# A change to a kernel

A Trainium2 kernel in Tile for eight cores. Each change is traced through the code before it is run; then its result is given, and at the end why.

## The inputs

From the reference program:

~~~python
kernel_name = 'mk_xattn_seq_d1_seqx_r4_2646a0'
~~~

The reference program's inputs, by name, type and shape, before any split over the cores:

~~~text
x: bfloat16 [2, 1024, 256]
ctx_1024: bfloat16 [2, 77, 256]
L0_xattn_sa_wq: bfloat16 [256, 256]
L0_xattn_sa_bq: bfloat16 [256]
L0_xattn_sa_wk: bfloat16 [256, 256]
L0_xattn_sa_bk: bfloat16 [256]
L0_xattn_sa_wv: bfloat16 [256, 256]
L0_xattn_sa_bv: bfloat16 [256]
L0_xattn_sa_wo: bfloat16 [256, 256]
L0_xattn_sa_bo: bfloat16 [256]
L0_xattn_ca_wq: bfloat16 [256, 256]
L0_xattn_ca_bq: bfloat16 [256]
L0_xattn_ca_wk: bfloat16 [256, 256]
L0_xattn_ca_bk: bfloat16 [256]
L0_xattn_ca_wv: bfloat16 [256, 256]
L0_xattn_ca_bv: bfloat16 [256]
L0_xattn_ca_wo: bfloat16 [256, 256]
L0_xattn_ca_bo: bfloat16 [256]
L0_xattn_ln1_g: bfloat16 [256]
L0_xattn_ln1_b: bfloat16 [256]
L0_xattn_ln2_g: bfloat16 [256]
L0_xattn_ln2_b: bfloat16 [256]
L0_xattn_ln3_g: bfloat16 [256]
L0_xattn_ln3_b: bfloat16 [256]
L0_xattn_router_w: bfloat16 [256, 8]
L0_xattn_router_b: bfloat16 [8]
L0_xattn_e_w1: bfloat16 [8, 256, 1024]
L0_xattn_e_b1: bfloat16 [8, 1024]
L0_xattn_e_w2: bfloat16 [8, 1024, 256]
L0_xattn_e_b2: bfloat16 [8, 256]
~~~

## The kernel

This version passes the check below. Lines that stand in the diff are not repeated here, as marked.

~~~python
import numpy as np
import ml_dtypes
import concourse.bass as bass
import concourse.tile as tile
from concourse import mybir
BF = mybir.dt.bfloat16
F32 = mybir.dt.float32
U32 = mybir.dt.uint32
AF = mybir.ActivationFunctionType
ALU = mybir.AluOpType
D, H, HD, FF, E = 256, 16, 16, 1024, 8
SK = 77
CAP = 64
NEG = -1.0e30
def input_shard_spec():
    return {
        "x": ("core_a", None, None),
        "ctx_1024": ("core_a", None, None),
    }
def _tables():
    p = np.arange(128)
    cols = {}
    cols["i32"] = (p[:, None] == np.arange(32)[None, :]).astype(np.float32)
    cols["tri"] = (p[:, None] < p[None, :]).astype(np.float32) + 128.0 * np.eye(128)
    cols["iota"] = np.tile(128 + np.arange(CAP)[None, :], (128, 1))
    ind = np.zeros((128, 8, CAP))
    for f in range(8):
        ind[f, f, :] = 1.0
    cols["ind"] = ind.reshape(128, 8 * CAP)
    cols["mask8"] = np.where(p[:, None] // 16 == np.arange(8)[None, :], 0.25, 0.0)
    off, parts, o = {}, [], 0
    for k, v in cols.items():
        off[k] = (o, o + v.shape[1])
        o += v.shape[1]
        parts.append(v)
    tab = np.concatenate(parts, axis=1).astype(ml_dtypes.bfloat16)
    k = np.arange(128)
    msk = np.stack(
        [
            np.where((p[:, None] < 32) & (k[None, :] > 4 * p[:, None] + r), NEG, 0.0)
            for r in range(4)
        ]
    ).astype(ml_dtypes.bfloat16)
    return tab, off, msk, np.eye(128).astype(ml_dtypes.bfloat16)
def kernel(tc, ins, outs):
    nc = tc.nc
    I = {k.replace("L0_xattn_", ""): v[tuple(slice(None) for _ in v.shape)] for k, v in ins.items()}
    out = outs[0][:, :, :]
    tab_np, off, msk_np, id_np = _tables()
# ... lines 50 to 67 stand in the diff
        r_pe = nc.tensor.partition_id() % 4
# ... lines 69 to 82 stand in the diff
            i = CN.index(name)
            with nc.allow_non_contiguous_dma(reason="small bias columns"):
                eng.dma_start(out=cols[:, 2 * i : 2 * i + 2], in_=I[name].rearrange("(k p) -> p k", p=128))
# ... lines 86 to 157 stand in the diff
        wu = pbig()
        for i in range(6):
            nc.tensor.matmul(wu[:, i % 2, :], zer[:, 0:128], zer[:], start=True, stop=True)
        xT = S([128, 2, 1024], name="xT")
# ... lines 162 to 232 stand in the diff
            on = S([128, H, HD], name="on" + nm)
# ... lines 234 to 259 stand in the diff
            z = S([128, D], name="z" + nm)
# ... lines 261 to 272 stand in the diff
            xn = S([128, D], name="xn" + nm)
            nc.gpsimd.tensor_tensor(xn[:], xg[:], b, ALU.add)
            return xn
        def cross(t, zT):
            nm = f"c{t}"
            q2 = S([128, 2, 128], name="q2" + nm)
            ps = psm([128, 2, 128])
            for m in range(2):
                for k in range(2):
# ... lines 282 to 287 stand in the diff
                for a in range(8):
                    nc.tensor.matmul(Sp[0:SK, a // 4, (a % 4) * 128 : (a % 4 + 1) * 128], K2[:, m, a, :], q2[:, m, :], start=True, stop=True)
# ... lines 290 to 300 stand in the diff
            for k in range(2):
                nc.tensor.matmul(ps[:], zT[:, k, :], F["rw"][:, k, :], start=(k == 0), stop=(k == 1))
            lg = S([128, E], F32, name="lg" + nm)
            nc.vector.tensor_tensor(lg[:], ps[:], F["rb"][:], ALU.add)
            mx = S([128, E], F32, name="mx" + nm)
# ... lines 306 to 311 stand in the diff
            for h in range(2):
# ... lines 313 to 318 stand in the diff
                cs = slice(256 * h, 256 * h + 256)
                for k in range(2):
# ... lines 321 to 330 stand in the diff
            nc.vector.tensor_scalar(den[:], th[:], -1.0, 1.0, ALU.mult, ALU.add)
            rd = S([128, E], F32, name="rd" + nm)
# ... lines 333 to 390 stand in the diff
                cc.remote_dma_broadcast_einops(ev[:], yo[:], remote_sem=recv, repeat="R p f -> S p R f")
# ... lines 392 to 464 stand in the diff
~~~

## The check

Each version is built for the chip and then run in the instruction-level simulator with its race detector on. The run must end, and the outputs must be finite and agree with the reference within bounds. A version can fail by a data race, a semaphore race, a deadlock, NaN or inf, wrong values, a read of memory that it has not written, or a refusal by the build. The simulator fills memory that was never written with NaN and refuses most reads of bytes that still belong to an earlier tile. Tile gives a tile its slot at its first write; tiles of one tag take their slots in the order in which the code first writes them, while other ready work may be reordered; a deadlock over slots is found when the kernel is built.

## Change 1, to the kernel above

~~~diff
--- before.py
+++ after.py
@@ -50,18 +50,21 @@
     tab_d = nc.inline_tensor(tab_np, name="ctab")
     msk_d = nc.inline_tensor(msk_np, name="cmask")
     id_d = nc.inline_tensor(id_np, name="cident")
+    ET = mybir.EngineType
     psS_cm = tc.psum_pool(name="psS", bufs=2)
     with (
         tc.sbuf_pool(name="sb", bufs=1) as sb,
         tc.psum_pool(name="psC", bufs=1) as psC,
+        tc.manual_schedule(engines={ET.PE, ET.Activation, ET.DVE, ET.Pool, ET.SP}),
     ):
         psS = psS_cm.__enter__()
-        def S(shape, dt=BF, name=None):
-            return sb.tile(shape, dt, name=name, tag=name)
+        st, F, W, R = {}, {}, {}, {}
+        def S(shape, dt=BF, name=None, bufs=None):
+            return sb.tile(shape, dt, name=name, tag=name, bufs=bufs)
         def pbig(dt=F32, shape=(128, 2, 512)):
             return psS.tile(list(shape), dt, name="big", tag="big")
-        def pcb():
-            return psC.tile([128, 2, 512], F32, name="cb", tag="cb")
+        def pcb(dt=F32, shape=(128, 2, 512)):
+            return psC.tile(list(shape), dt, name="cb", tag="cb")
         def psm(shape, dt=F32):
             return psC.tile(shape, dt, name="sm", tag="sm")
         r_act = nc.scalar.partition_id() % 4
@@ -69,14 +72,14 @@
         x = I["x"][0]
         x_sb = S([128, 8, D], name="x_sb")
         xv = x.rearrange("(j p) d -> p j d", p=128)
+        identt = S([128, 128], name="ident")
+        ident = identt[:]
         nc.sync.dma_start(out=x_sb[:, 0:4, :], in_=xv[:, 0:4, :])
-        identt = S([128, 128], name="ident")
         nc.scalar.dma_start(out=identt[:], in_=id_d[:, :])
-        ident = identt[:]
         def loadw(eng, name):
             t = S([128, 2, D], name=name)
             eng.dma_start(out=t[:], in_=I[name].rearrange("(k p) n -> p k n", p=128))
-            return t
+            W[name] = t
         cols = S([128, 16], name="cols")
         CN = ["sa_bq", "sa_bk", "ca_bq", "ca_bk", "ln1_g", "ln1_b", "ln2_g", "ln2_b"]
         def loadcol(eng, name):
@@ -86,72 +89,74 @@
         def loadrow(eng, name, n=D):
             t = S([128, n], name=name + "_r")
             eng.dma_start(out=t[:], in_=I[name].unsqueeze(0).broadcast_to([128, n]))
-            return t
-        W, R = {}, {}
-        W["sa_wk"] = loadw(nc.sync, "sa_wk")
-        W["sa_wq"] = loadw(nc.scalar, "sa_wq")
+            R[name] = t
+        loadw(nc.scalar, "sa_wq")
+        loadw(nc.sync, "sa_wk")
+        loadcol(nc.gpsimd, "sa_bq")
         loadcol(nc.gpsimd, "sa_bk")
-        loadcol(nc.gpsimd, "sa_bq")
         tab = S([128, tab_np.shape[1]], name="tab")
-        nc.sync.dma_start(out=tab[:], in_=tab_d[:, :])
         def T(k):
             return tab[:, off[k][0] : off[k][1]]
+        zer = S([128, 512], name="zer")
+        nc.vector.memset(zer[:], 0.0)
+        dum = S([128, 1], F32, name="dum")
+        nc.scalar.activation(dum[:], zer[:, 0:1], AF.Exp)
+        nc.sync.dma_start(out=tab[:], in_=tab_d[:, :])
         mskt = S([128, 128], name="mskt")
         nc.scalar.dma_start(out=mskt[:], in_=msk_d[bass.ds(r_act, 1)][0])
-        W["sa_wv"] = loadw(nc.sync, "sa_wv")
-        R["sa_bv"] = loadrow(nc.gpsimd, "sa_bv")
         nc.sync.dma_start(out=x_sb[:, 4:8, :], in_=xv[:, 4:8, :])
+        loadw(nc.sync, "sa_wv")
+        loadrow(nc.gpsimd, "sa_bv")
         xq = S([128, 2, D], name="xq")
         xqv = x.rearrange("(t p r) d -> r p t d", r=4, t=2)
         nc.scalar.dma_start(out=xq[:], in_=xqv[bass.ds(r_act, 1)][0])
-        W["sa_wo"] = loadw(nc.sync, "sa_wo")
+        loadw(nc.sync, "sa_wo")
         ctx_sb = S([SK, D], name="ctx_sb")
         nc.sync.dma_start(out=ctx_sb[:], in_=I["ctx_1024"][0])
         for n in ["ca_wk", "ca_wv", "ca_wq", "ca_wo"]:
-            W[n] = loadw(nc.sync, n)
-        R["sa_bo"] = loadrow(nc.gpsimd, "sa_bo")
+            loadw(nc.sync, n)
+        V = S([128, 8, H, 17], name="V")
+        V2 = S([SK, H, 17], name="V2")
+        mhalf = S([128, 1], F32, name="mhalf")
+        nc.gpsimd.memset(mhalf[:], -0.5)
+        nc.gpsimd.memset(V[:, :, :, 16:17], 1.0)
+        nc.gpsimd.memset(V2[:, :, 16:17], 1.0)
+        loadrow(nc.gpsimd, "sa_bo")
         for n in ["ca_bk", "ca_bq", "ln1_g", "ln1_b", "ln2_g", "ln2_b"]:
             loadcol(nc.gpsimd, n)
         for n in ["ca_bv", "ln1_g", "ln1_b", "ca_bo", "ln2_g", "ln2_b", "ln3_g", "ln3_b"]:
-            R[n] = loadrow(nc.gpsimd, n)
+            loadrow(nc.gpsimd, n)
         rw = S([128, 2, E], name="rw")
         nc.sync.dma_start(out=rw[:], in_=I["router_w"].rearrange("(k p) n -> p k n", p=128))
-        R["router_b"] = loadrow(nc.sync, "router_b", E)
+        loadrow(nc.sync, "router_b", E)
+        b1s = S([64, 128], name="b1s")
+        nc.sync.dma_start(out=b1s[:], in_=I["e_b1"].rearrange("e (f p) -> (e f) p", p=128))
         w1, w2 = [], []
         for c in range(4):
             a = S([128, 2, 2, FF], name=f"w1_{c}")
             nc.sync.dma_start(out=a[:], in_=I["e_w1"][2 * c : 2 * c + 2].rearrange("e (k p) f -> p e k f", p=128))
             w1.append(a)
-        b1t = S([128, E, 128], name="b1t")
-        nc.vector.memset(b1t[:], 0.0)
-        nc.sync.dma_start(out=b1t[0:8, :, :], in_=I["e_b1"].rearrange("e (f p) -> f e p", p=128))
+        b2t = S([128, 4, D], name="b2t")
+        b2v = I["e_b2"].rearrange("(c h) d -> h c d", h=2)
+        for hh in range(2):
+            nc.sync.dma_start(out=b2t[64 * hh : 64 * hh + 64], in_=b2v[hh].unsqueeze(0).broadcast_to([64, 4, D]))
         for c in range(4):
             b = S([128, 2, 8, D], name=f"w2_{c}")
             nc.sync.dma_start(out=b[:], in_=I["e_w2"][2 * c : 2 * c + 2].rearrange("e (f p) d -> p e f d", p=128))
             w2.append(b)
-        b2t = S([128, 4, D], name="b2t")
-        b2v = I["e_b2"].rearrange("(c h) d -> h c d", h=2)
-        for hh in range(2):
-            nc.sync.dma_start(out=b2t[64 * hh : 64 * hh + 64], in_=b2v[hh].unsqueeze(0).broadcast_to([64, 4, D]))
-        zer = S([128, 512], name="zer")
-        nc.vector.memset(zer[:], 0.0)
-        mhalf = S([128, 1], F32, name="mhalf")
-        nc.gpsimd.memset(mhalf[:], -0.5)
-        V = S([128, 8, H, 17], name="V")
-        nc.gpsimd.memset(V[:, :, :, 16:17], 1.0)
-        V2 = S([SK, H, 17], name="V2")
-        nc.gpsimd.memset(V2[:, :, 16:17], 1.0)
         Pd = {}
-        for d in range(4):
+        for d in range(2):
             for m in range(2):
                 P = S([128, 8, 128], name=f"P{d}_{m}")
                 if d > 0:
-                    nc.gpsimd.memset(P[:, :, 0 : 32 * d], 0.0)
+                    nc.vector.memset(P[:, :, 0 : 32 * d], 0.0)
                 Pd[d, m] = P
+        for d in range(2, 4):
+            P = S([128, 16, 128], name=f"P{d}")
+            nc.vector.memset(P[:, :, 0 : 32 * d], 0.0)
+            Pd[d] = P
         colf = S([128, 16], F32, name="colf")
         mask8 = S([128, 8], F32, name="mask8")
-        nc.vector.tensor_copy(colf[:, 0:4], cols[:, 0:4])
-        nc.vector.tensor_copy(mask8[:], T("mask8"))
         def C(name, k):
             i = 2 * CN.index(name) + k
             return colf[:, i : i + 1]
@@ -162,71 +167,103 @@
         KT = S([128, 2, 1024], name="KT")
         QZ = S([128, 2, 2, 8, 128], name="QZ")
         Qs = S([128, 2, 2, 128], name="Qs")
-        bvb = R["sa_bv"][:].rearrange("p (h e) -> p h e", h=H)
-        def keys_half(hh):
-            ps = pbig(BF, (128, 2, 1024))
+        def x_transpose(hh, ps):
             for k in range(2):
                 for j in range(4):
                     nc.tensor.transpose(ps[:, k, j * 128 : (j + 1) * 128], x_sb[:, 4 * hh + j, k * 128 : (k + 1) * 128], ident)
+                sl = slice(hh * 512, hh * 512 + 512)
+                if k == 0 or hh == 1:
+                    nc.vector.tensor_copy(xT[:, k, sl], ps[:, k, 0:512])
+                else:
+                    nc.scalar.copy(xT[:, k, sl], ps[:, k, 0:512])
+        def key_mm(hh, m, pk):
             sl = slice(hh * 512, hh * 512 + 512)
-            nc.vector.tensor_copy(xT[:, 0, sl], ps[:, 0, 0:512])
-            nc.scalar.copy(xT[:, 1, sl], ps[:, 1, 0:512])
-            pk = pbig()
+            for k in range(2):
+                nc.tensor.matmul(pk[:, m, :], W["sa_wk"][:, k, m * 128 : (m + 1) * 128], xT[:, k, sl], start=(k == 0), stop=(k == 1))
+        def key_ev(hh, m, pk):
+            sl = slice(hh * 512, hh * 512 + 512)
+            if hh == 0:
+                nc.scalar.activation(KT[:, m, sl], pk[:, m, :], AF.Identity, bias=C("sa_bk", m))
+            else:
+                nc.vector.tensor_scalar(KT[:, m, sl], pk[:, m, :], C("sa_bk", m), None, ALU.add)
+        def query_mm(t):
+            ps = psm([128, 2, 128])
             for m in range(2):
                 for k in range(2):
-                    nc.tensor.matmul(pk[:, m, :], W["sa_wk"][:, k, m * 128 : (m + 1) * 128], xT[:, k, sl], start=(k == 0), stop=(k == 1))
-            for m in range(2):
-                nc.scalar.activation(KT[:, m, sl], pk[:, m, :], AF.Identity, bias=C("sa_bk", m))
-        def queries(t):
-            xTr = [xT[:, k, t * 512 : (t + 1) * 512].rearrange("p (q r) -> p r q", r=4)[:, bass.ds(r_pe, 1), :] for k in range(2)]
-            for m in range(2):
-                ps = psm([128, 1, 128])
-                for k in range(2):
-                    nc.tensor.matmul(ps[:], W["sa_wq"][:, k, m * 128 : (m + 1) * 128], xTr[k], start=(k == 0), stop=(k == 1))
-                nc.vector.tensor_scalar(Qs[:, m, t, :], ps[:, 0, :], C("sa_bq", m), None, ALU.add)
-                for a in range(8):
-                    nc.vector.tensor_scalar(QZ[:, m, t, a, :], Qs[:, m, t, :], mask8[:, a : a + 1], None, ALU.mult)
+                    xTr = xT[:, k, t * 512 : (t + 1) * 512].rearrange("p (q r) -> p r q", r=4)[:, bass.ds(r_pe, 1), :]
+                    nc.tensor.matmul(ps[:, m : m + 1, :], W["sa_wq"][:, k, m * 128 : (m + 1) * 128], xTr, start=(k == 0), stop=(k == 1))
+            return ps
+        def query_ev(t, m, ps):
+            nc.vector.tensor_scalar(Qs[:, m, t, :], ps[:, m, :], C("sa_bq", m), None, ALU.add)
+        def query_mask(t, m, eng):
+            for a in range(8):
+                if eng is nc.gpsimd:
+                    eng.tensor_scalar(QZ[:, m, t, a, :], Qs[:, m, t, :], mask8[:, a : a + 1], 1.0, ALU.mult, ALU.mult)
+                else:
+                    eng.tensor_scalar(QZ[:, m, t, a, :], Qs[:, m, t, :], mask8[:, a : a + 1], None, ALU.mult)
         def values(kb2):
             ps = pcb()
             for u in range(2):
                 kb = kb2 * 2 + u
                 for k in range(2):
                     nc.tensor.matmul(ps[:, u, 0:256], xT[:, k, kb * 128 : (kb + 1) * 128], W["sa_wv"][:, k, :], start=(k == 0), stop=(k == 1))
+            bvb = R["sa_bv"][:].rearrange("p (h e) -> p h e", h=H)
             for u in range(2):
                 nc.vector.tensor_tensor(V[:, kb2 * 2 + u, :, 0:16], ps[:, u, 0:256].rearrange("p (h e) -> p h e", h=H), bvb, ALU.add)
-        keys_half(0)
-        queries(0)
-        values(0)
-        values(1)
-        def attn(t, part):
-            if part == 0:
-                acc = psS.tile([128, H, 17], F32, name="acc", tag="acc", bufs=1)
-                nc.tensor.matmul(acc[:], zer[:, 0:128], zer[:, 0:272].rearrange("p (h e) -> p h e", h=H), start=True, stop=False, skip_group_check=True)
-                st["acc", t] = acc
-                kbs = range(0, 4)
-            else:
-                acc = st["acc", t]
-                kbs = range(4, 8)
+        def attn(t):
+            acc = psS.tile([128, H, 17], F32, name="acc", tag="acc", bufs=1)
+            st["acc", t] = acc
             nkb = 4 * t + 4
-            for kb in kbs:
+            groups = []
+            for kb in range(0, nkb):
                 d = kb - 4 * t
+                if d < 2:
+                    groups += [(kb, d, (0,)), (kb, d, (1,))]
+                else:
+                    groups.append((kb, d, (0, 1)))
+            if t == 1:
+                groups = [g for g in groups if g[0] < 4 and g[2] == (0,)] + [g for g in groups if g[0] < 4 and g[2] == (1,)] + groups[8:]
+            def scores(g):
+                kb, d, ms = g
                 n = 128 if d < 0 else 128 - 32 * d
-                for m in range(2):
-                    Sp = pbig()
+                Sp = pbig()
+                i32 = T("i32").unsqueeze(1)
+                if len(ms) == 1:
+                    m = ms[0]
                     for b in range(2):
                         o = Sp[:, b, 0 : 4 * n].rearrange("p (a q) -> p a q", a=4)
                         nc.tensor.matmul(o, KT[:, m, kb * 128 : (kb + 1) * 128], QZ[:, m, t, 4 * b : 4 * b + 4, 128 - n :], start=True, stop=(d < 0))
                         if d >= 0:
-                            i32 = T("i32").unsqueeze(1).broadcast_to([128, 4, 32])
-                            nc.tensor.matmul(o[:, :, 0:32], mskt[:], i32, start=False, stop=True)
+                            nc.tensor.matmul(o[:, :, 0:32], mskt[:], i32.broadcast_to([128, 4, 32]), start=False, stop=True)
+                    src = Sp[:, :, 0 : 4 * n].rearrange("p b (a q) -> p b a q", q=n)
                     P = Pd[d, m] if d >= 0 else S([128, 8, 128], name=f"Pf{kb % 2}_{m}")
-                    nc.scalar.activation(
-                        P[:, :, 128 - n :].rearrange("p (b a) q -> p b a q", b=2),
-                        Sp[:, :, 0 : 4 * n].rearrange("p b (a q) -> p b a q", q=n),
-                        AF.Exp,
-                    )
+                    dst = P[:, :, 128 - n :].rearrange("p (b a) q -> p b a q", b=2)
+                else:
+                    for m in ms:
+                        o = Sp[:, m, 0 : 8 * n].rearrange("p (a q) -> p a q", a=8)
+                        nc.tensor.matmul(o, KT[:, m, kb * 128 : (kb + 1) * 128], QZ[:, m, t, :, 128 - n :], start=True, stop=False)
+                        nc.tensor.matmul(o[:, :, 0:32], mskt[:], i32.broadcast_to([128, 8, 32]), start=False, stop=True)
+                    src = Sp[:, :, 0 : 8 * n].rearrange("p b (a q) -> p b a q", q=n)
+                    P = Pd[d]
+                    dst = P[:, :, 128 - n :].rearrange("p (b a) q -> p b a q", b=2)
+                nc.scalar.activation(dst, src, AF.Exp)
+                return P
+            def pv(g, P):
+                kb, d, ms = g
+                for i, m in enumerate(ms):
                     for a in range(8):
-                        nc.tensor.matmul(acc[:, m * 8 + a, :], P[:, a, :], V[:, kb, m * 8 + a, :], start=False, stop=(kb == nkb - 1), skip_group_check=True)
+                        nc.tensor.matmul(acc[:, m * 8 + a, :], P[:, i * 8 + a, :], V[:, kb, m * 8 + a, :], start=False, stop=(kb == nkb - 1), skip_group_check=True)
+            def cost(g):
+                n = 128 if g[1] < 0 else 128 - 32 * g[1]
+                return (8 * len(g[2]) * n + 61) / 1200.0 + 0.01
+            Ps = [scores(groups[0]), scores(groups[1])]
+            nc.tensor.matmul(acc[:], zer[:, 0:128], zer[:, 0:272].rearrange("p (h e) -> p h e", h=H), start=True, stop=False, skip_group_check=True)
+            yield cost(groups[0]) + 0.3
+            for i, g in enumerate(groups):
+                if i + 2 < len(groups):
+                    Ps.append(scores(groups[i + 2]))
+                pv(g, Ps[i])
+                yield cost(groups[min(i + 1, len(groups) - 1)])
         def norm_proj(acc, wo, res, nm):
             rs = S([128, H], F32, name="rs" + nm)
             nc.vector.reciprocal(rs[:], acc[:, :, 16])
@@ -234,26 +271,26 @@
             for k in range(2):
                 hs = slice(8 * k, 8 * k + 8)
                 nc.vector.tensor_tensor(on[:, hs, :], acc[:, hs, 0:16], rs[:, hs].unsqueeze(2).broadcast_to([128, 8, HD]), ALU.mult)
+            yield 0.9
             ps = psm([128, 2, 128], BF)
             onf = on[:].rearrange("p h e -> p (h e)")
             for k in range(2):
                 nc.tensor.transpose(ps[:, k, :], onf[:, k * 128 : (k + 1) * 128], ident)
             oT = S([128, 2, 128], name="oT" + nm)
             nc.vector.tensor_copy(oT[:], ps[:])
+            yield 0.7
             pw = psm([128, D])
             nc.tensor.matmul(pw[:], ident, res, start=True, stop=False)
             for k in range(2):
                 nc.tensor.matmul(pw[:], oT[:, k, :], wo[:, k, :], start=False, stop=(k == 1))
-            return pw
+            st["pw"] = pw
         def ln_stats(y, nm):
-            st = S([128, 6], F32, name="st" + nm)
-            nc.vector.bn_stats(st[:], y)
+            s6 = S([128, 6], F32, name="st" + nm)
+            nc.vector.bn_stats(s6[:], y)
             mv = S([128, 2], F32, name="mv" + nm)
-            nc.vector.bn_aggr(mv[:], st[:])
-            ve = S([128, 1], F32, name="ve" + nm)
-            nc.vector.tensor_scalar(ve[:], mv[:, 1:2], 1e-5, None, ALU.add)
+            nc.vector.bn_aggr(mv[:], s6[:])
             rstd = S([128, 1], F32, name="rstd" + nm)
-            nc.gpsimd.tensor_tensor(rstd[:], ve[:], mhalf[:], ALU.pow)
+            nc.gpsimd.tensor_scalar(rstd[:], mv[:, 1:2], 1e-5, -0.5, ALU.add, ALU.pow)
             return mv, rstd
         def ln_z(y, nm):
             mv, rstd = ln_stats(y[:], nm)
@@ -261,12 +298,13 @@
             for k in range(2):
                 ks = slice(k * 128, k * 128 + 128)
                 nc.vector.tensor_scalar(z[:, ks], y[:, ks], mv[:, 0:1], rstd[:], ALU.subtract, ALU.mult)
+            yield 2.9
             ps = psm([128, 2, 128], BF)
             for k in range(2):
                 nc.tensor.transpose(ps[:, k, :], z[:, k * 128 : (k + 1) * 128], ident)
             zT = S([128, 2, 128], name="zT" + nm)
             nc.vector.tensor_copy(zT[:], ps[:])
-            return z, zT
+            st["z"] = (z, zT)
         def affine(z, g, b, nm):
             xg = S([128, D], F32, name="xg" + nm)
             nc.gpsimd.tensor_tensor(xg[:], z[:], R[g][:], ALU.mult)
@@ -282,6 +320,7 @@
                     nc.tensor.matmul(ps[:, m, :], F["wq"][:, k, m * 128 : (m + 1) * 128], zT[:, k, :], start=(k == 0), stop=(k == 1))
             for m in range(2):
                 nc.vector.tensor_scalar(q2[:, m, :], ps[:, m, :], F["bq"][:, m : m + 1], None, ALU.add)
+            yield 1.0
             P2 = []
             for m in range(2):
                 Sp = pcb()
@@ -290,11 +329,12 @@
                 P = S([SK, 8, 128], name=f"P2{t}_{m}")
                 nc.scalar.activation(P[:].rearrange("p (b a) q -> p b (a q)", b=2), Sp[0:SK], AF.Exp)
                 P2.append(P)
+                yield 1.7
             acc = psm([128, H, 17])
             for m in range(2):
                 for a in range(8):
                     nc.tensor.matmul(acc[:, m * 8 + a, :], P2[m][:, a, :], V2[:, m * 8 + a, :], start=True, stop=True)
-            return acc
+            st["acc2"] = acc
         def route(t, z, zT, x2):
             nm = f"r{t}"
             ps = psm([128, E])
@@ -306,6 +346,7 @@
             nc.vector.max(mx[:], lg[:])
             M = S([128, E], name="M" + nm)
             nc.vector.tensor_scalar(M[:], lg[:], mx[:, 1:2], None, ALU.is_ge)
+            yield 0.9
             pp = psm([128, E])
             nc.tensor.matmul(pp[:], T("tri"), M[:], start=True, stop=True)
             Sel = S([128, E, CAP], name="Sel" + nm)
@@ -313,6 +354,8 @@
                 es = slice(4 * h, 4 * h + 4)
                 nc.vector.tensor_tensor(Sel[:, es], T("iota").unsqueeze(1).broadcast_to([128, 4, CAP]), pp[:, es].unsqueeze(2).broadcast_to([128, 4, CAP]), ALU.is_equal)
             Xg = S([128, 2, E, CAP], name="Xg" + nm)
+            st["Xg", t] = Xg
+            yield 0.7
             pb = pcb()
             for h in range(2):
                 es = slice(4 * h, 4 * h + 4)
@@ -321,10 +364,13 @@
                     nc.tensor.matmul(pb[:, k, cs], z[:, k * 128 : (k + 1) * 128], Sel[:, es].rearrange("p e s -> p (e s)"), start=True, stop=True)
                 nc.vector.tensor_scalar(Xg[:, 0, es].rearrange("p e s -> p (e s)"), pb[:, 0, cs], C("ln2_g", 0), C("ln2_b", 0), ALU.mult, ALU.add)
                 nc.scalar.activation(Xg[:, 1, es].rearrange("p e s -> p (e s)"), pb[:, 1, cs], AF.Identity, bias=C("ln2_b", 1), scale=C("ln2_g", 1))
+            st["routed", t] = True
+            yield 0.6
             dm = S([128, E], F32, name="dm" + nm)
             nc.vector.tensor_scalar(dm[:], mx[:], mx[:, 0:1], None, ALU.subtract)
             th = S([128, E], F32, name="th" + nm)
             nc.scalar.activation(th[:], dm[:], AF.Tanh, scale=0.5)
+            yield 0.4
             num = S([128, E], F32, name="num" + nm)
             nc.vector.tensor_scalar(num[:], th[:], 1.0, None, ALU.add)
             den = S([128, E], F32, name="den" + nm)
@@ -333,58 +379,102 @@
             nc.vector.reciprocal(rd[:], den[:])
             ex = S([128, E], F32, name="ex" + nm)
             nc.vector.tensor_tensor(ex[:], num[:], rd[:], ALU.mult)
+            yield 0.4
             sm = S([128, 1], F32, name="sm" + nm)
             nc.vector.reduce_sum(sm[:], ex[:], axis=mybir.AxisListType.X)
             rsm = S([128, 1], F32, name="rsm" + nm)
             nc.vector.reciprocal(rsm[:], sm[:])
+            yield 0.3
             dd = S([128, 1], F32, name="dd" + nm)
             nc.vector.tensor_scalar(dd[:], ex[:, 1:2], ex[:, 0:1], rsm[:], ALU.subtract, ALU.mult)
             tt = S([128, 1], F32, name="tt" + nm)
             nc.scalar.activation(tt[:], dd[:], AF.Tanh, scale=-0.5)
-            wts = S([128, 2], F32, name="wts" + nm)
-            nc.vector.tensor_scalar(wts[:, 0:1], tt[:], 0.5, 0.5, ALU.mult, ALU.add)
-            nc.vector.tensor_scalar(wts[:, 1:2], tt[:], -0.5, 0.5, ALU.mult, ALU.add)
+            yield 0.5
+            w2nd = S([128, 1], F32, name="wts" + nm)
+            nc.vector.tensor_scalar(w2nd[:], tt[:], -0.5, 0.5, ALU.mult, ALU.add)
             f1 = S([128, E], F32, name="f1" + nm)
             nc.vector.tensor_scalar(f1[:], lg[:], mx[:, 0:1], tt[:], ALU.is_ge, ALU.mult)
             f2 = S([128, E], F32, name="f2" + nm)
-            nc.vector.scalar_tensor_tensor(f2[:], M[:], wts[:, 1:2], f1[:], ALU.mult, ALU.add)
+            nc.vector.scalar_tensor_tensor(f2[:], M[:], w2nd[:], f1[:], ALU.mult, ALU.add)
             SW = S([128, E, CAP], name="SW" + nm)
             nc.gpsimd.tensor_tensor(SW[:], Sel[:], f2[:].unsqueeze(2).broadcast_to([128, E, CAP]), ALU.mult)
+            yield 2.2
             pt = psm([128, 4, 128], BF)
             swf = SW[:].rearrange("p e s -> p (e s)")
             for c in range(4):
                 nc.tensor.transpose(pt[:, c, :], swf[:, c * 128 : (c + 1) * 128], ident)
             SWT = S([128, 4, 128], name="SWT" + nm)
             nc.vector.tensor_copy(SWT[:], pt[:])
-            return Xg, SWT
-        def moe(t, Xg, SWT, x2):
+            st["SWT", t] = SWT
+        def chain(t):
+            yield from norm_proj(st["acc", t], W["sa_wo"], xr[:, t, :], f"a{t}")
+            yield from ln_z(st["pw"], f"l1{t}")
+            z1, z1T = st["z"]
+            xr2 = affine(z1, "ln1_g", F["lb"][:], f"l1{t}")
+            yield 0.4
+            yield from cross(t, z1T)
+            st["crossed", t] = True
+            yield 0.5
+            yield from norm_proj(st["acc2"], W["ca_wo"], xr2[:], f"b{t}")
+            yield from ln_z(st["pw"], f"l2{t}")
+            z2, z2T = st["z"]
+            x2 = affine(z2, "ln2_g", R["ln2_b"][:], f"l2{t}")
+            st["x2", t] = x2
+            yield 0.4
+            yield from route(t, z2, z2T, x2)
+        def moe(t):
             nm = f"m{t}"
-            py = psE.tile([128, D], F32, name="py", tag="py", bufs=1)
-            nc.tensor.matmul(py[:], ident, x2[:], start=True, stop=False, skip_group_check=True)
-            for c in range(4):
-                hT = S([128, 2, 8, CAP], name=f"hT_{c}")
-                for u in range(2):
-                    e = 2 * c + u
-                    ph = psE.tile([128, 8, CAP], F32, name="ph", tag="ph", bufs=3)
-                    nc.tensor.matmul(ph[:].rearrange("p f s -> p (f s)"), b1t[:, e, :], T("ind"), start=True, stop=False, skip_group_check=True)
-                    for f in range(8):
-                        for k in range(2):
-                            nc.tensor.matmul(ph[:, f, :], w1[c][:, u, k, f * 128 : (f + 1) * 128], Xg[:, k, e, :], start=False, stop=(k == 1), skip_group_check=True)
-                    nc.scalar.activation(hT[:, u], ph[:], AF.Gelu)
+            hT = {}
+            def up(e):
+                c, u = divmod(e, 2)
+                if u == 0:
+                    hT[c] = S([128, 2, 8, CAP], name=f"hT_{c}")
+                ph = psE.tile([128, 8, CAP], F32, name="ph", tag="ph", bufs=3)
+                for f in range(8):
+                    for k in range(2):
+                        nc.tensor.matmul(ph[:, f, :], w1[c][:, u, k, f * 128 : (f + 1) * 128], Xg[:, k, e, :], start=(k == 0), stop=(k == 1))
+                hb = S([128, 8, CAP], F32, name="hb", bufs=3)
+                nc.vector.tensor_tensor(hb[:], ph[:], F["b1"][:, e * 8 : e * 8 + 8].unsqueeze(2).broadcast_to([128, 8, CAP]), ALU.add)
+                nc.scalar.activation(hT[c][:, u], hb[:], AF.Gelu)
+            def down(c):
                 pe = psE.tile([128, D], F32, name="pe", tag="pe", bufs=1)
                 for f in range(8):
                     for u in range(2):
-                        nc.tensor.matmul(pe[64 * u : 64 * u + 64, :], hT[:, u, f, :], w2[c][:, u, f, :], start=(f == 0), stop=(f == 7), skip_group_check=True)
+                        nc.tensor.matmul(pe[64 * u : 64 * u + 64, :], hT[c][:, u, f, :], w2[c][:, u, f, :], start=(f == 0), stop=(f == 7), skip_group_check=True)
                 eo = S([128, D], name=f"eo_{c}")
                 nc.vector.tensor_tensor(eo[:], pe[:], b2t[:, c, :], ALU.add)
-                nc.tensor.matmul(py[:], SWT[:, c, :], eo[:], start=False, stop=(c == 3), skip_group_check=True)
+                return eo
+            def scatter(c, eo):
+                nc.tensor.matmul(st["py", t][:], st["SWT", t][:, c, :], eo[:], start=False, stop=(c == 3), skip_group_check=True)
+            Xg = st["Xg", t]
+            dt = 0.62
+            for e in range(4):
+                up(e)
+                yield dt
+            py = psE.tile([128, D], F32, name="py", tag="py", bufs=1)
+            st["py", t] = py
+            nc.tensor.matmul(py[:], ident, st["x2", t][:], start=True, stop=False, skip_group_check=True)
+            prev = None
+            for c in range(4):
+                eo = down(c)
+                yield 1.2
+                for e in (2 * c + 4, 2 * c + 5):
+                    if e < 8:
+                        up(e)
+                        yield dt
+                if prev is not None:
+                    scatter(*prev)
+                prev = (c, eo)
+            yield 0.3
+            scatter(*prev)
             mv, rstd = ln_stats(py[:], nm)
             t1 = S([128, D], F32, name="t1" + nm)
             nc.vector.scalar_tensor_tensor(t1[:], py[:], mv[:, 0:1], R["ln3_g"][:], ALU.subtract, ALU.mult)
             yo = S([128, D], name="yo" + nm)
             nc.vector.scalar_tensor_tensor(yo[:], t1[:], rstd[:], R["ln3_b"][:], ALU.mult, ALU.add)
-            return yo
-        def gather(t, yo):
+            st["yo", t] = yo
+        def gather(t):
+            yo = st["yo", t]
             ev = S([128, 8, D], name=f"every{t}")
             with tc.collective(replica_groups=[list(range(8))], shared_outs=[ev[:]], sems=1) as cc:
                 (recv,) = cc.sems
@@ -392,73 +482,123 @@
                 cc.wait_inc(recv, 16, acquire=[ev[:]])
             ov = out.rearrange("b (t p r) d -> t p b (r d)", t=2, r=4)[t]
             nc.sync.dma_start(out=ov, in_=ev[:].rearrange("p (b r) d -> p b (r d)", b=2))
-        st = {}
-        F = {}
-        attn(0, 0)
-        keys_half(1)
-        queries(1)
-        values(2)
-        values(3)
-        nc.vector.tensor_copy(colf[:, 4:16], cols[:, 4:16])
         xr = S([128, 2, D], name="xr")
-        for t in range(2):
-            nc.gpsimd.tensor_tensor(xr[:, t, :], xq[:, t, :], R["sa_bo"][:], ALU.add)
-        F["lb"] = S([128, D], F32, name="lb")
-        nc.gpsimd.tensor_tensor(F["lb"][:], R["ln1_b"][:], R["ca_bo"][:], ALU.add)
         ctxT = S([128, 2, SK], name="ctxT")
-        ps = psm([128, 2, 128], BF)
-        for k in range(2):
-            nc.tensor.transpose(ps[:, k, 0:SK], ctx_sb[:, k * 128 : (k + 1) * 128], ident[0:SK, 0:SK])
-        nc.vector.tensor_copy(ctxT[:], ps[:, :, 0:SK])
         K2s = S([128, 2, SK], name="K2s")
         K2 = S([128, 2, 8, SK], name="K2")
-        ps = psm([128, 2, SK])
+        def second_half():
+            values(0)
+            yield 0.8
+            values(1)
+            yield 0.8
+            x_transpose(1, pcb(BF, (128, 2, 1024)))
+            yield 0.9
+            pq = query_mm(1)
+            pk = pcb()
+            key_mm(1, 0, pk)
+            query_ev(1, 0, pq)
+            query_ev(1, 1, pq)
+            query_mask(1, 0, nc.vector)
+            query_mask(1, 1, nc.gpsimd)
+            yield 1.2
+            key_mm(1, 1, pk)
+            for m in range(2):
+                key_ev(1, m, pk)
+            yield 1.6
+            values(2)
+            yield 0.9
+            values(3)
+            yield 0.9
+            nc.vector.tensor_copy(colf[:, 4:16], cols[:, 4:16])
+            for t in range(2):
+                nc.gpsimd.tensor_tensor(xr[:, t, :], xq[:, t, :], R["sa_bo"][:], ALU.add)
+            F["lb"] = S([128, D], F32, name="lb")
+            ps = pcb(BF, (128, 2, 1024))
+            for k in range(2):
+                nc.tensor.transpose(ps[:, k, 0:SK], ctx_sb[:, k * 128 : (k + 1) * 128], ident[0:SK, 0:SK])
+            nc.vector.tensor_copy(ctxT[:], ps[:, :, 0:SK])
+            yield 0.8
+            ps = pcb()
+            for m in range(2):
+                for k in range(2):
+                    nc.tensor.matmul(ps[:, m, 0:SK], W["ca_wk"][:, k, m * 128 : (m + 1) * 128], ctxT[:, k, :], start=(k == 0), stop=(k == 1))
+            for m in range(2):
+                nc.vector.tensor_scalar(K2s[:, m, :], ps[:, m, 0:SK], C("ca_bk", m), None, ALU.add)
+            for m in range(2):
+                for a in range(8):
+                    nc.gpsimd.tensor_scalar(K2[:, m, a, :], K2s[:, m, :], mask8[:, a : a + 1], 1.0, ALU.mult, ALU.mult)
+            nc.gpsimd.tensor_tensor(F["lb"][:], R["ln1_b"][:], R["ca_bo"][:], ALU.add)
+            yield 0.8
+            ps = pcb()
+            for k in range(2):
+                nc.tensor.matmul(ps[0:SK, 0, 0:D], ctxT[:, k, :], W["ca_wv"][:, k, :], start=(k == 0), stop=(k == 1))
+            nc.vector.tensor_tensor(V2[:, :, 0:16], ps[0:SK, 0, 0:D].rearrange("p (h e) -> p h e", h=H), R["ca_bv"][0:SK, :].rearrange("p (h e) -> p h e", h=H), ALU.add)
+            F["wq"] = S([128, 2, D], name="wqf")
+            F["rw"] = S([128, 2, E], name="rwf")
+            F["bq"] = S([128, 2], F32, name="bqf")
+            F["rb"] = S([128, E], F32, name="rbf")
+            for k in range(2):
+                nc.vector.tensor_scalar(F["wq"][:, k, :], W["ca_wq"][:, k, :], C("ln1_g", k), None, ALU.mult)
+                nc.vector.tensor_scalar(F["rw"][:, k, :], rw[:, k, :], C("ln2_g", k), None, ALU.mult)
+            yield 0.8
+            ps = pcb()
+            cb_ = 2 * CN.index("ln1_b")
+            for m in range(2):
+                for k in range(2):
+                    nc.tensor.matmul(ps[:, 0, m : m + 1], W["ca_wq"][:, k, m * 128 : (m + 1) * 128], cols[:, cb_ + k : cb_ + k + 1], start=(k == 0), stop=(k == 1))
+            nc.vector.tensor_tensor(F["bq"][:], ps[:, 0, 0:2], colf[:, 4:6], ALU.add)
+            cb_ = 2 * CN.index("ln2_b")
+            for k in range(2):
+                nc.tensor.matmul(ps[:, 1, 0:E], cols[:, cb_ + k : cb_ + k + 1].broadcast_to([128, 128]), rw[:, k, :], start=(k == 0), stop=(k == 1))
+            nc.vector.tensor_tensor(F["rb"][:], ps[:, 1, 0:E], R["router_b"][:], ALU.add)
+            yield 0.8
+            ps = pcb(BF, (128, 2, 1024))
+            nc.tensor.transpose(ps[:, 0, 0:64], b1s[:], ident[0:64, 0:64])
+            F["b1"] = S([128, 64], F32, name="b1c")
+            nc.vector.tensor_copy(F["b1"][:], ps[:, 0, 0:64])
+        def run(streams, until=None):
+            while streams and not (until and until()):
+                s = min(streams, key=lambda v: v[0])
+                try:
+                    s[0] += next(s[1])
+                except StopIteration:
+                    streams.remove(s)
+                    st["end", id(s[1])] = s[0]
+                    st["now"] = s[0]
+            return streams
+        ps = pbig(BF, (128, 2, 1024))
+        x_transpose(0, ps)
+        pk = pbig()
+        nc.vector.tensor_copy(colf[:, 0:4], cols[:, 0:4])
+        pq = query_mm(0)
+        query_ev(0, 0, pq)
+        query_ev(0, 1, pq)
+        nc.vector.tensor_copy(mask8[:], T("mask8"))
         for m in range(2):
-            for k in range(2):
-                nc.tensor.matmul(ps[:, m, :], W["ca_wk"][:, k, m * 128 : (m + 1) * 128], ctxT[:, k, :], start=(k == 0), stop=(k == 1))
-        for m in range(2):
-            nc.vector.tensor_scalar(K2s[:, m, :], ps[:, m, :], C("ca_bk", m), None, ALU.add)
-        for m in range(2):
-            for a in range(8):
-                nc.gpsimd.tensor_scalar(K2[:, m, a, :], K2s[:, m, :], mask8[:, a : a + 1], 1.0, ALU.mult, ALU.mult)
-        ps = psm([SK, D])
-        for k in range(2):
-            nc.tensor.matmul(ps[:], ctxT[:, k, :], W["ca_wv"][:, k, :], start=(k == 0), stop=(k == 1))
-        nc.vector.tensor_tensor(V2[:, :, 0:16], ps[:].rearrange("p (h e) -> p h e", h=H), R["ca_bv"][0:SK, :].rearrange("p (h e) -> p h e", h=H), ALU.add)
-        F["wq"] = S([128, 2, D], name="wqf")
-        F["rw"] = S([128, 2, E], name="rwf")
-        F["bq"] = S([128, 2], F32, name="bqf")
-        F["rb"] = S([128, E], F32, name="rbf")
-        for k in range(2):
-            nc.vector.tensor_scalar(F["wq"][:, k, :], W["ca_wq"][:, k, :], C("ln1_g", k), None, ALU.mult)
-            nc.vector.tensor_scalar(F["rw"][:, k, :], rw[:, k, :], C("ln2_g", k), None, ALU.mult)
-        ps = psm([128, 2, 4])
-        cb_ = 2 * CN.index("ln1_b")
-        for m in range(2):
-            for k in range(2):
-                nc.tensor.matmul(ps[:, m, 0:1], W["ca_wq"][:, k, m * 128 : (m + 1) * 128], cols[:, cb_ + k : cb_ + k + 1], start=(k == 0), stop=(k == 1))
-        nc.vector.tensor_tensor(F["bq"][:], ps[:, :, 0], colf[:, 4:6], ALU.add)
-        ps = psm([128, E])
-        cb_ = 2 * CN.index("ln2_b")
-        for k in range(2):
-            nc.tensor.matmul(ps[:], cols[:, cb_ + k : cb_ + k + 1].broadcast_to([128, 128]), rw[:, k, :], start=(k == 0), stop=(k == 1))
-        nc.vector.tensor_tensor(F["rb"][:], ps[:], R["router_b"][:], ALU.add)
-        def chain(t):
-            pw = norm_proj(st["acc", t], W["sa_wo"], xr[:, t, :], f"a{t}")
-            z1, z1T = ln_z(pw, f"l1{t}")
-            xr2 = affine(z1, "ln1_g", F["lb"][:], f"l1{t}")
-            acc2 = cross(t, z1T)
-            pw = norm_proj(acc2, W["ca_wo"], xr2[:], f"b{t}")
-            z2, z2T = ln_z(pw, f"l2{t}")
-            x2 = affine(z2, "ln2_g", R["ln2_b"][:], f"l2{t}")
-            Xg, SWT = route(t, z2, z2T, x2)
-            st["moe", t] = (Xg, SWT, x2)
-        chain(0)
-        attn(1, 0)
-        attn(1, 1)
-        chain(1)
+            key_mm(0, m, pk)
+            key_ev(0, m, pk)
+            query_mask(0, m, nc.vector)
+        a0 = attn(0)
+        sh = [0.5, second_half()]
+        ss = [[0.0, a0], sh]
+        run(ss, lambda: not any(v[1] is a0 for v in ss))
+        now = st["now"]
+        a1 = attn(1)
+        c0 = [now, chain(0)]
+        ss = [v for v in ss] + [[now, a1], c0]
+        run(ss, lambda: not any(v[1] is a1 for v in ss))
+        now = st["now"]
         psS_cm.__exit__(None, None, None)
         with tc.psum_pool(name="psE", bufs=1, reuse_waits="tile") as psE:
-            for t in range(2):
-                yo = moe(t, *st["moe", t])
-                gather(t, yo)
+            c1 = [now, chain(1)]
+            ss.append(c1)
+            run(ss, lambda: ("routed", 0) in st and ("crossed", 1) in st)
+            m0 = [c1[0], moe(0)]
+            ss.append(m0)
+            run(ss, lambda: ("yo", 0) in st)
+            gather(0)
+            run(ss, lambda: ("routed", 1) in st)
+            m1 = [c1[0], moe(1)]
+            ss.append(m1)
+            run(ss)
+            gather(1)
~~~

### Trace

1. Hunks in order.
 - Pools: `tc.manual_schedule` over all five engines; `S` gains `bufs`; `pcb` takes a dtype and shape.
 - Loads: reordered, and the helpers now store into `W` and `R`. `b1t` becomes `b1s` [64,128], P tiles 2 and 3 are merged to [128,16,128], and the memsets move.
 - `keys_half` and `queries` are split into `x_transpose`, `key_mm`, `key_ev`, `query_mm`, `query_ev` and `query_mask`.
 - `attn` is a generator with lookahead 2 and merged groups, writing tags `big` and `acc`.
 - `norm_proj`, `ln_z`, `cross`, `route` and `moe` become generators passing data through `st`. `ln_stats` uses one gpsimd tensor_scalar with pow.
 - `moe`: the bias moves to a DVE add into `hb` (bufs 3).
 - The setup after self-attention becomes `second_half()`, including the writes of `xr`, `K2`, `V2` and the `F` entries. `run` interleaves streams by the smallest clock.

2. PSUM. `big` is 2×512×4 = 4 KiB, two banks, times 2 bufs = 4; `acc` is 16×17×4 = 1088 B, one bank. `cb` takes 2 banks and `sm` 1, so 8 in all. After psS leaves, `ph` 3 + `py` 1 + `pe` 1 + 3 = 8. The bf16 form (2×1024×2 B) is also 4 KiB. It fits the 8 banks the Trainium skill's PSUM page gives.

3. Merged groups. For d=2, n=64, `Sp[:, m, 0 : 8 * n]` is 512 fp32, exactly one bank; for d=3, n=32, it is 256. The mask matmul with `start=False` adds to columns the first matmul has just written. `pv` indexes `P[:, i * 8 + a, :]`, up to 15 of 16. The columns below 32·d are zeroed by the memset, 64 and 96 wide. Shapes agree.

4. Trace order now comes from the clocks, so every read must be traced after its write. Is V written before `pv`? `a0` starts at 0 and `sh` at 0.5. The costs of the six groups of `attn(0)` are (1024+61)/1200+0.01 = 0.914 twice, 0.701 twice, 0.914 and 0.4875. drop At 0.5 `values(0)` is traced, then `a0` at 1.214 does `pv` for kb 0. `values(1)` comes at 1.3, and kb 2 is read at 4.444. Ordered.

5. When does `a0` end? 1.214 + 0.914 + 0.701 + 0.701 + 0.914 + 0.4875 + 0.4875 = 5.419. `sh` meanwhile goes 0.5, 1.3, 2.1, 3.0 (queries and first key half), 4.2 (second key half), 5.8. At 5.419 `a0` is the minimum, stops, and `now` = 5.419. QZ for t=1 and the second KT half are already traced, so `a1` can read them.

6. Slot `acc`, bufs 1: `a1` stands before `c0` in `ss`, both at 5.419, so `acc` of t=1 is first written in the code before chain(0) reads `acc` of t=0. Is that a cycle? PE waits at the zeroing matmul for the DVE reads `nc.vector.reciprocal(rs[:], acc[:, :, 16])` and the two multiplies. Those are the very next step traced (`c0` at 5.419, `sh` at 5.8), and they need only the earlier `pv` matmuls. DVE proceeds without PE, so PE is freed; no cycle.

7. Now the operands of chain(0). It opens with `norm_proj(st["acc", t], W["sa_wo"], xr[:, t, :], ...)`. The steps are: at 5.419 the reciprocal and multiplies, `yield 0.9`, giving 6.319; at 6.319 the transposes and `oT`, `yield 0.7`, giving 7.019; at 7.019 `nc.tensor.matmul(pw[:], ident, res, start=True, stop=False)`, where `res` is `xr[:, 0, :]`.

8. Who writes `xr`, and when? Only `nc.gpsimd.tensor_tensor(xr[:, t, :], xq[:, t, :], R["sa_bo"][:], ALU.add)` in `second_half`, after the yield that follows `values(3)`. From 5.8: `values(2)` is traced, 0.9, to 6.7; `values(3)` at 6.7, 0.9, to 7.6; the `xr` writes are traced at 7.6.

9. The picks after 5.419, in order: a1 5.419→6.633; c0 5.419→6.319; sh 5.8→6.7; c0 6.319→7.019; a1 6.633→7.547; sh 6.7→7.6; then the candidates are a1 7.547, sh 7.6 and c0 7.019. The minimum is `c0`, so the matmul on `xr` is traced 0.58 ahead of the writes. Does anything else write `xr`? `xr = S([128, 2, D], name="xr")` only declares it, and no memset touches it. The removed block wrote `xr` directly before `chain(0)`; that order is gone. No dependency can make the matmul follow a write traced later: the later write is only ordered behind the read. `xr` has no slot or contents at that read.

10. Do the other moved producers come in time? After `ln_z`'s 2.9, `c0` is at 9.919, where it reads `F["lb"]`, created at 7.6 and written at 8.4. `cross` at 10.32 reads `F["wq"]` (9.2) and `F["bq"]` (10.0). K2 is written at 8.4 and read at 11.32; V2 is written at 9.2 and read at 14.72. These are in order, so `xr` is the lone late producer there.

11. Does the `sm` slot cycle where `acc2` is held over `yield 0.5`? For t=0 that is 14.72 to 15.22. `sh` finished at 10.8 and chain(1) starts at a1's end, about 18.15, so no other `psm` falls in between. For t=1 it is near 27.45, after chain(0) ends near 26.1, and `moe` uses no `sm`. No cycle, and `st["acc2"]` is not overwritten.

12. Operands of `moe`: `F["b1"]` is [128,64], indexed `e * 8 + f`, matching the `(e f)` row order of `b1s`. It is traced at 10.8, before any `up`. `hb` is written by DVE and read by Gelu.

13. Weighing: the read of `xr` before any write follows from fixed constants, on every schedule. At best it takes unwritten bytes, at worst a tile without a slot. The build might report it as a blocked slot instead, but the plain description is a read of memory never written. The forecast is a failure of that kind.

Verdict before the run: it reads memory that it has not written, or goes out of bounds (chance of passing: 6 in 100).

### Result

The version was refused by the build.

~~~text
AssertionError: tensor_scalar on nc.gpsimd: op0=add and op1=pow must each be one of bypass, add, subtract, mult, max, min, is_equal, is_gt, is_ge, is_le, is_lt, the Pool engine's TENSOR_SCALAR op set (neuron-cc: NCC_IXCG966 "Instruction engine check failed (Pool)"; a bit-vector op pair is a Vector-engine-only form there, NCC_IBIR766). not_equal and the bit-vector ops run on nc.vector.tensor_scalar; divide, pow, mod and abs_max on neither engine's tensor_scalar
~~~

## Trying a fix

The message refuses `tensor_scalar` on nc.gpsimd with op0=add and op1=pow: pow is outside the Pool engine's listed set. The changed line in `ln_stats` is `nc.gpsimd.tensor_scalar(rstd[:], mv[:, 1:2], 1e-5, -0.5, ALU.add, ALU.pow)`. The repair has to supply the same power by an accepted form. The passing kernel had one: a Vector add into `ve`, then a Pool `tensor_tensor` pow with `mhalf`, whose tile and memset are still there.

One ordering slip remains behind it. Steps 7 to 9 hold: `xr` is read at 7.019 and written at 7.6, so its writes have to move ahead of that, here to the step at 3.0. Also, `psS_cm.__exit__` now precedes chain(1), whose first step reads `acc` of t=1 from that pool; the patch traces that step before the exit.

~~~diff
--- before.py
+++ after.py
@@ -291,5 +291,7 @@
             nc.vector.bn_aggr(mv[:], s6[:])
             rstd = S([128, 1], F32, name="rstd" + nm)
-            nc.gpsimd.tensor_scalar(rstd[:], mv[:, 1:2], 1e-5, -0.5, ALU.add, ALU.pow)
+            ve = S([128, 1], F32, name="ve" + nm)
+            nc.vector.tensor_scalar(ve[:], mv[:, 1:2], 1e-5, None, ALU.add)
+            nc.gpsimd.tensor_tensor(rstd[:], ve[:], mhalf[:], ALU.pow)
             return mv, rstd
         def ln_z(y, nm):
@@ -501,4 +503,6 @@
             query_mask(1, 0, nc.vector)
             query_mask(1, 1, nc.gpsimd)
+            for t in range(2):
+                nc.gpsimd.tensor_tensor(xr[:, t, :], xq[:, t, :], R["sa_bo"][:], ALU.add)
             yield 1.2
             key_mm(1, 1, pk)
@@ -511,6 +515,4 @@
             yield 0.9
             nc.vector.tensor_copy(colf[:, 4:16], cols[:, 4:16])
-            for t in range(2):
-                nc.gpsimd.tensor_tensor(xr[:, t, :], xq[:, t, :], R["sa_bo"][:], ALU.add)
             F["lb"] = S([128, D], F32, name="lb")
             ps = pcb(BF, (128, 2, 1024))
@@ -589,7 +591,8 @@
         run(ss, lambda: not any(v[1] is a1 for v in ss))
         now = st["now"]
+        c1 = [now, chain(1)]
+        c1[0] += next(c1[1])
         psS_cm.__exit__(None, None, None)
         with tc.psum_pool(name="psE", bufs=1, reuse_waits="tile") as psE:
-            c1 = [now, chain(1)]
             ss.append(c1)
             run(ss, lambda: ("routed", 0) in st and ("crossed", 1) in st)
~~~

The power runs in the form that passed before, and each `ve` costs four bytes per partition before padding. The `xr` writes are traced at 3.0, before any chain starts, and no clock moves. The last reads of `acc` precede the exit of its pool. The new risk is small; what is left is a fault that the refusal hid, most likely a slot wait under the manual schedule, where `Pf0_0` is written again before its last reader is traced. Chance of passing: 77 in 100.

The patched version passed the check.

The run confirms that the restored pair is accepted and that the patched version gives right values; it was not run on a chip. The patch cures the fault and gives up the fused instruction. No run tested the `xr` and `acc` hunks alone. Nothing shows that the first step of chain(1) has to be traced before the exit: no printed message refuses a read of `acc` after `psS_cm.__exit__(None, None, None)`.

## Why change 1 failed

The builder checks the operators of `tensor_scalar` on nc.gpsimd against the Pool engine's set, and it asserts on the call itself, so tracing ends there and nothing is simulated. The rule comes from the message. It refuses `pow` in `tensor_scalar` on both engines, so moving the fused line to `nc.vector` would not help. Before the change `pow` was the operator of a `tensor_tensor`, with `mhalf` holding -0.5.

On a chip. The build refuses this version, so no program exists and nothing reaches a chip.

The trace in hindsight. Step 1 recorded "one gpsimd tensor_scalar with pow", but no later step visited it. Step 10 went through `ln_z` only for its time of 2.9 and took its operators as legal. The removed `ve` line, beside a still present `nc.gpsimd.memset(mhalf[:], -0.5)`, showed that `pow` had moved to another instruction and needed an operator check.

Step 13 ranked the `xr` read first. The refused call is reached in the same resumption of chain(0), at 7.019, because no `yield` lies between the `pw` matmuls and `ln_stats`, and it stops the build before the program is finished.

The recount of steps 4, 5, 7, 8 and 9 holds. The early read of `xr` is probably a real fault, but no run showed it: in the failing version the read is traced just before the refused call, which ends the build, so nothing was simulated, and the patched version traces the writes at 3.0.

To carry over. When a change moves an operator into `tensor_scalar`, for example by fusing two elementwise instructions, check each operator against the set the builder allows for that instruction on that engine. An operator accepted in `tensor_tensor` on Pool may be refused in `tensor_scalar` there.
